# Spreading each batch's residual, layer-norm and routing tail over the following units of the attention pipeline

A Trainium2 kernel in raw Bass, reviewed for correctness before it was run.

## The reference

~~~python
import numpy as np
import jax
import jax.numpy as jnp
def _softmax(x, axis=-1):
    return jax.nn.softmax(x, axis=axis)
def _gelu(x):
    return jax.nn.gelu(x, approximate=True)
def _silu(x):
    return jax.nn.silu(x)
def _sigmoid(x):
    return jax.nn.sigmoid(x)
def _layernorm(x, axis=-1, eps=1e-05):
    m = jnp.mean(x, axis=axis, keepdims=True)
    v = jnp.var(x, axis=axis, keepdims=True)
    return (x - m) / jnp.sqrt(v + eps)
def _scatter_add(tgt, idx, src, axis=0):
    return tgt.at[idx].add(src)
def _segment_sum(src, seg, n):
    return jax.ops.segment_sum(src, seg, n)
kernel_name = 'mk_seq_postln_d1_jaxref_r4_78abd4'
def setup_inputs(seed: int=0):
    np.random.seed(seed)
    _w = jnp.asarray
    def _L0_attn_setup():
        import jax, jax.numpy as jnp
        import numpy as np
        N_HEAD = 16
        LATENT = 32
        def _rotate_half(x):
            xe = x[..., ::2]
            xo = x[..., 1::2]
            return jnp.stack((-xo, xe), axis=-1).reshape(x.shape)
        def _rope_tables(T, latent_dim, dtype):
            inv_freq = 1.0 / 10000.0 ** (jnp.arange(0, latent_dim, 2, dtype=jnp.float32) / latent_dim)
            t = jnp.arange(T, dtype=jnp.float32)
            freqs = jnp.outer(t, inv_freq)
            cos = jnp.repeat(jnp.cos(freqs), 2, axis=-1)[:, :latent_dim]
            sin = jnp.repeat(jnp.sin(freqs), 2, axis=-1)[:, :latent_dim]
            return (cos.astype(dtype), sin.astype(dtype))
        key = jax.random.key(seed)
        ks = jax.random.split(key, 14)
        C = 256
        hd = C // N_HEAD
        L = LATENT
        s = 0.02
        return {'x': jax.random.normal(ks[0], (4, 512, C), jnp.float32), 'c_attn_w': jax.random.normal(ks[1], (3 * C, C), jnp.float32) * s, 'c_attn_b': jnp.zeros((3 * C,), jnp.float32), 'q2l_w': jax.random.normal(ks[2], (L, hd), jnp.float32) * s, 'q2l_b': jnp.zeros((L,), jnp.float32), 'kv2l_w': jax.random.normal(ks[3], (L, hd), jnp.float32) * s, 'kv2l_b': jnp.zeros((L,), jnp.float32), 'l2o_w': jax.random.normal(ks[4], (hd, L), jnp.float32) * s, 'l2o_b': jnp.zeros((hd,), jnp.float32), 'wqk_w': jax.random.normal(ks[5], (L, L), jnp.float32) * s, 'wqk_b': jnp.zeros((L,), jnp.float32), 'cproj_w': jax.random.normal(ks[6], (C, C), jnp.float32) * s, 'cproj_b': jnp.zeros((C,), jnp.float32)}
    _L0_attn_in = _L0_attn_setup()
    def _L0_ffn_setup():
        import jax, jax.numpy as jnp
        import numpy as np
        DIM = 256
        E = 8
        K = 2
        EPS = 1e-05
        def _ln(x, g, b):
            mu = jnp.mean(x, axis=-1, keepdims=True)
            var = jnp.mean(jnp.square(x - mu), axis=-1, keepdims=True)
            return (x - mu) * jax.lax.rsqrt(var + EPS) * g + b
        key = jax.random.key(seed)
        ks = jax.random.split(key, 8)
        H = 2 * DIM
        s_in = 1.0 / np.sqrt(DIM)
        s_h = 1.0 / np.sqrt(H)
        return {'x': jax.random.normal(ks[0], (2, 512, DIM), dtype=jnp.float32), 'gate_w': jax.random.uniform(ks[1], (DIM, E), minval=-s_in, maxval=s_in, dtype=jnp.float32), 'w1': jax.random.uniform(ks[2], (E, DIM, H), minval=-s_in, maxval=s_in, dtype=jnp.float32), 'b1': jax.random.uniform(ks[3], (E, H), minval=-s_in, maxval=s_in, dtype=jnp.float32), 'ln1_g': jnp.ones((E, H), dtype=jnp.float32), 'ln1_b': jnp.zeros((E, H), dtype=jnp.float32), 'w2': jax.random.uniform(ks[4], (E, H, DIM), minval=-s_h, maxval=s_h, dtype=jnp.float32), 'b2': jax.random.uniform(ks[5], (E, DIM), minval=-s_h, maxval=s_h, dtype=jnp.float32), 'ln_g': jnp.ones((DIM,), dtype=jnp.float32), 'ln_b': jnp.zeros((DIM,), dtype=jnp.float32)}
    _L0_ffn_in = _L0_ffn_setup()
    _d = {'L0_attn_x': _L0_attn_in['x'], 'L0_attn_c_attn_w': _L0_attn_in['c_attn_w'], 'L0_attn_c_attn_b': _L0_attn_in['c_attn_b'], 'L0_attn_q2l_w': _L0_attn_in['q2l_w'], 'L0_attn_q2l_b': _L0_attn_in['q2l_b'], 'L0_attn_kv2l_w': _L0_attn_in['kv2l_w'], 'L0_attn_kv2l_b': _L0_attn_in['kv2l_b'], 'L0_attn_l2o_w': _L0_attn_in['l2o_w'], 'L0_attn_l2o_b': _L0_attn_in['l2o_b'], 'L0_attn_wqk_w': _L0_attn_in['wqk_w'], 'L0_attn_wqk_b': _L0_attn_in['wqk_b'], 'L0_attn_cproj_w': _L0_attn_in['cproj_w'], 'L0_attn_cproj_b': _L0_attn_in['cproj_b'], 'L0_ffn_gate_w': _L0_ffn_in['gate_w'], 'L0_ffn_w1': _L0_ffn_in['w1'], 'L0_ffn_b1': _L0_ffn_in['b1'], 'L0_ffn_ln1_g': _L0_ffn_in['ln1_g'], 'L0_ffn_ln1_b': _L0_ffn_in['ln1_b'], 'L0_ffn_w2': _L0_ffn_in['w2'], 'L0_ffn_b2': _L0_ffn_in['b2'], 'L0_ffn_ln_g': _L0_ffn_in['ln_g'], 'L0_ffn_ln_b': _L0_ffn_in['ln_b']}
    _x0 = _d['L0_attn_x']
    _d['L0_attn_x'] = jax.random.normal(jax.random.fold_in(jax.random.key(seed), 1), (8, 1024, 256), dtype=_x0.dtype)
    del _x0
    return _d
def reference(L0_attn_x, L0_attn_c_attn_w, L0_attn_c_attn_b, L0_attn_q2l_w, L0_attn_q2l_b, L0_attn_kv2l_w, L0_attn_kv2l_b, L0_attn_l2o_w, L0_attn_l2o_b, L0_attn_wqk_w, L0_attn_wqk_b, L0_attn_cproj_w, L0_attn_cproj_b, L0_ffn_gate_w, L0_ffn_w1, L0_ffn_b1, L0_ffn_ln1_g, L0_ffn_ln1_b, L0_ffn_w2, L0_ffn_b2, L0_ffn_ln_g, L0_ffn_ln_b):
    def _L0_attn_ref(x, c_attn_w, c_attn_b, q2l_w, q2l_b, kv2l_w, kv2l_b, l2o_w, l2o_b, wqk_w, wqk_b, cproj_w, cproj_b):
        import jax, jax.numpy as jnp
        import numpy as np
        N_HEAD = 16
        LATENT = 32
        def _rotate_half(x):
            xe = x[..., ::2]
            xo = x[..., 1::2]
            return jnp.stack((-xo, xe), axis=-1).reshape(x.shape)
        def _rope_tables(T, latent_dim, dtype):
            inv_freq = 1.0 / 10000.0 ** (jnp.arange(0, latent_dim, 2, dtype=jnp.float32) / latent_dim)
            t = jnp.arange(T, dtype=jnp.float32)
            freqs = jnp.outer(t, inv_freq)
            cos = jnp.repeat(jnp.cos(freqs), 2, axis=-1)[:, :latent_dim]
            sin = jnp.repeat(jnp.sin(freqs), 2, axis=-1)[:, :latent_dim]
            return (cos.astype(dtype), sin.astype(dtype))
        B, T, C = x.shape
        H = N_HEAD
        hd = C // H
        L = q2l_w.shape[0]
        qkv = x @ c_attn_w.T + c_attn_b
        q, k, v = jnp.split(qkv, 3, axis=2)
        def heads(t):
            return t.reshape(B, T, H, hd).transpose(0, 2, 1, 3)
        q, k, v = (heads(q), heads(k), heads(v))
        q_lat = q @ q2l_w.T + q2l_b
        k_lat = k @ kv2l_w.T + kv2l_b
        v_lat = v @ kv2l_w.T + kv2l_b
        cos, sin = _rope_tables(T, L, x.dtype)
        cos = cos[None, None]
        sin = sin[None, None]
        q_lat = q_lat * cos + _rotate_half(q_lat) * sin
        k_lat = k_lat * cos + _rotate_half(k_lat) * sin
        q_for_k = q_lat @ wqk_w.T + wqk_b
        att = jnp.einsum('bhql,bhkl->bhqk', q_for_k, k_lat) * L ** (-0.5)
        causal = jnp.tril(jnp.ones((T, T), dtype=bool))
        att = jnp.where(causal[None, None], att, -jnp.inf)
        att = jax.nn.softmax(att, axis=-1)
        y_lat = jnp.einsum('bhqk,bhkl->bhql', att, v_lat)
        y = y_lat @ l2o_w.T + l2o_b
        y = y.transpose(0, 2, 1, 3).reshape(B, T, C)
        return y @ cproj_w.T + cproj_b
    def _L0_ffn_ref(x, gate_w, w1, b1, ln1_g, ln1_b, w2, b2, ln_g, ln_b):
        import jax, jax.numpy as jnp
        import numpy as np
        DIM = 256
        E = 8
        K = 2
        EPS = 1e-05
        def _ln(x, g, b):
            mu = jnp.mean(x, axis=-1, keepdims=True)
            var = jnp.mean(jnp.square(x - mu), axis=-1, keepdims=True)
            return (x - mu) * jax.lax.rsqrt(var + EPS) * g + b
        shape = x.shape
        xf = x.reshape(-1, shape[-1])
        gates = jax.nn.softmax(xf @ gate_w, axis=-1)
        topw, topi = jax.lax.top_k(gates, K)
        topw = topw / jnp.sum(topw, axis=-1, keepdims=True)
        combine = jnp.sum(topw[:, :, None] * jax.nn.one_hot(topi, E, dtype=xf.dtype), axis=1)
        h = jnp.einsum('td,edh->teh', xf, w1) + b1
        h = _ln(h, ln1_g, ln1_b)
        h = jax.nn.gelu(h, approximate=False)
        y = jnp.einsum('teh,ehd->ted', h, w2) + b2
        out = jnp.einsum('ted,te->td', y, combine)
        out = _ln(out + xf, ln_g, ln_b)
        return out.reshape(shape)
    x = L0_attn_x
    x = _layernorm(x + _L0_attn_ref(x, L0_attn_c_attn_w, L0_attn_c_attn_b, L0_attn_q2l_w, L0_attn_q2l_b, L0_attn_kv2l_w, L0_attn_kv2l_b, L0_attn_l2o_w, L0_attn_l2o_b, L0_attn_wqk_w, L0_attn_wqk_b, L0_attn_cproj_w, L0_attn_cproj_b), axis=-1)
    x = _layernorm(x + _L0_ffn_ref(x, L0_ffn_gate_w, L0_ffn_w1, L0_ffn_b1, L0_ffn_ln1_g, L0_ffn_ln1_b, L0_ffn_w2, L0_ffn_b2, L0_ffn_ln_g, L0_ffn_ln_b), axis=-1)
    return x
_drawn_inputs = setup_inputs
def setup_inputs(seed=0):
    import zlib
    import numpy as np
    out = dict(_drawn_inputs(seed))
    spreads = {'L0_attn_c_attn_b': (0.0, 0.8),
     'L0_attn_q2l_b': (0.0, 0.8),
     'L0_attn_kv2l_b': (0.0, 0.8),
     'L0_attn_l2o_b': (0.0, 0.1),
     'L0_attn_wqk_b': (0.0, 0.8),
     'L0_attn_cproj_b': (0.0, 0.1),
     'L0_ffn_ln1_g': (1.0, 0.2),
     'L0_ffn_ln1_b': (0.0, 0.569),
     'L0_ffn_ln_g': (1.0, 0.2),
     'L0_ffn_ln_b': (0.0, 0.1)}
    factors = {'L0_attn_c_attn_w': 8.0,
     'L0_attn_q2l_w': 8.0,
     'L0_attn_kv2l_w': 8.0,
     'L0_attn_l2o_w': 7.786,
     'L0_attn_wqk_w': 8.0,
     'L0_ffn_b1': 6.037,
     'L0_ffn_b2': 5.949}
    for name, (base, spread) in spreads.items():
        noise = np.random.default_rng([zlib.crc32(name.encode()), seed]).standard_normal(out[name].shape)
        drawn = base * np.exp(spread * noise) if base else spread * noise
        out[name] = jnp.asarray(drawn.astype(out[name].dtype))
    for name, factor in factors.items():
        out[name] = (out[name] * factor).astype(out[name].dtype)
    return out
~~~

## The kernel before

This version passed the check below.

Parts that the change does not touch are left out, as marked.

~~~python
from contextlib import ExitStack
import numpy as np
import concourse.bass as bass
from concourse import mybir
F32, F32R, BF16 = mybir.dt.float32, mybir.dt.float32r, mybir.dt.bfloat16
I32, U32 = mybir.dt.int32, mybir.dt.uint32
ACT = mybir.ActivationFunctionType
ALU = mybir.AluOpType
AX_X = mybir.AxisListType.X
P = 128
B, T, C = 8, 1024, 256
NH, HD, L = 16, 16, 32
HG = P // L
GROUPS = NH // HG
KC = C // P
TB = T // P
HALF = 512
E, H = 8, 512
FC = H // P
TILES = B * TB
MAX_TILES = 2 * TILES + E
HALF_TILES = MAX_TILES // 2
CAP = B * T + P
ROWS = E * CAP + E * P
CG = 4
BF16_BITS = ("mask", "before", "ones")
EPS = 1e-5
NEG = -1e30
STEPS = [(0, (0, 1)), (0, (2, 3)), (1, (0, 1)), (1, (2, 3)), (1, (4, 5)), (1, (6, 7))]
DIAG_STEPS = (0, 1, 4, 5)
UNITS = GROUPS * B
VW = HD + 1
def weight_phase(nc, dram, wts, consts, lat_dram, token_of_row, xs):
    with ExitStack() as ctx:
        sb = lambda name, shape, dt=F32: ctx.enter_context(nc.sbuf_tensor(name, shape, dt))
        sem = lambda name: ctx.enter_context(nc.semaphore(name))
# ... lines 37 to 52 left out
        lat_ps = [ctx.enter_context(nc.psum_tensor(f"lat_ps{i}", [P, HALF], F32)) for i in range(4)]
        vo_ps = [ctx.enter_context(nc.psum_tensor(f"vo_ps{i}", [P, HALF], F32)) for i in range(2)]
        m_ps = ctx.enter_context(nc.psum_tensor("m_ps", [P, HALF], F32))
        b_ps = ctx.enter_context(nc.psum_tensor("b_ps", [P, HALF], F32))
# ... lines 57 to 90 left out
        def _(pe):
# ... lines 92 to 119 left out
            for i in range(2):
                last = nc.tensor.matmul(m_ps[:, 0:C], vo_b[:, i, :], wts["cproj"][:, i, :], start=i == 0, stop=i == 1)
            last.then_inc(products_done, 1)
        @block.vector
        def _(dve):
            dve.wait_ge(products_done, 1)
            nc.vector.tensor_copy(vo_m[:], m_ps[:, 0:P]).then_inc(m_copied, 1)
            nc.vector.tensor_scalar(wts["wqk"][:], wqk_raw[:], L ** -0.5, None, ALU.mult)
            nc.vector.tensor_scalar(wts["q_bias"][:], qb_raw[:], L ** -0.5, None, ALU.mult)
            for kc in range(KC):
                for side in range(2):
# ... lines 131 to 140 left out
            nc.vector.tensor_scalar(vo_b[:].rearrange("p i c -> p (i c)"), b_ps[:, 2 * P:4 * P], lo_b[:, 0:1], None,
                                    ALU.add).then_inc(vo_b_ready, 1)
            for kc in range(KC):
                nc.vector.tensor_copy(wts["vo_hi"][:, kc, :], vo_ps[kc][:, 0:C]).then_inc(vo_hi_ready, 1)
            dve.wait_ge(vo_hi_ready, KC)
            for kc in range(KC):
                nc.vector.tensor_tensor(wts["vo_lo"][:, kc, :], vo_ps[kc][:, 0:C],
                                        wts["vo_hi"][:, kc, :].bitcast(F32), ALU.subtract)
            dve.wait_ge(x_loaded, 16 * KC)
            for kc in range(KC):
                nc.vector.tensor_copy(xs["hi"][:, kc, :], x_raw[kc][:]).then_inc(x_split, 1)
            for kc in range(KC):
                dve.wait_ge(x_split, kc + 1)
                nc.vector.tensor_tensor(xs["lo"][:, kc, :], x_raw[kc][:], xs["hi"][:, kc, :].bitcast(F32),
                                        ALU.subtract).then_inc(x_split, 1)
            for side in range(2):
                nc.vector.tensor_scalar(wts["lat_bias"][:, side, :], b_ps[:, GROUPS * side:GROUPS * side + GROUPS],
                                        lat_b[:, side:side + 1], None, ALU.add)
            dve.wait_ge(products_done, 2 * KC + 3)
            nc.vector.tensor_tensor(wts["z_bias"][:], m_ps[:, 0:C], cproj_b[:], ALU.add).then_inc(split, 1)
            dve.wait_ge(split, 1)
            dve.wait_ge(x_split, 2 * KC)
PLACES = {
    "B": (0, 0),     "LAT": (-53.5, 0), "Uq": (-50.25, 0.875), "SWAPq": (-49.25, 0), "ROPEq": (-45, 0), "WQ": (-41.5, 1.625),
    "QL": (-41, 1.125), "STACKq": (-32.25, 0.875), "Uk": (-43.75, 0.625), "SWAPk": (-43, 0), "ROPEk": (-37.25, 0.5),
    "KH": (-34.75, 1.75), "KL": (-33.75, 1.875), "STACKk": (-29.75, 6.375), "S": (-27.75, 22.375), "MT": (-4.5, 0),
    "MD": (-3.25, 0), "PV": (5.25, 2), "OE": (11.5, 15.625), "PACK": (24.75, 0), "RCP": (28.75, 0), "INV": (31.25, 0),
    "Y": (36.5, 0), "X": (-60.75, 2.5), "V": (-23.5, 1.5), "RES": (4.5, 0), "ZB": (10.75, 0), "C": (39.5, 1),
    "NORM": (43.5, 0), "NX": (49.25, 0.75), "ZT": (53.5, 1.5), "G": (54.5, 1.5), "STORE": (68.25, 0),
    "R": (66.5, 0.375), "CNT": (72.25, 0.375), "SCAT": (77, 3.5)}
LAGS = {"sync": {}, "tensor": {}, "scalar": {}, "vector": {}, "gpsimd": {}}
def attention_phase(nc, dram, wts, consts, xs, lat_dram, inv_dram, x1_dram, token_of_row, routes, tail, attention,
                    ffn):
    with ExitStack() as ctx:
        sb = lambda name, shape, dt=F32: attention.enter_context(nc.sbuf_tensor(name, shape, dt))
        sem = lambda name: ctx.enter_context(nc.semaphore(name))
        lat_w = sb("lat_w", [P, KC, 2, 2, P], F32R)
        x_raw, x_hi, x_lo = xs["raw"], xs["hi"], xs["lo"]
        u = [sb(f"u{s}", [P, T]) for s in range(2)]
        u_rot = [sb(f"u_rot{s}", [P, T]) for s in range(2)]
        hi = u_rot
        q_stack = [sb("q_stack_a", [3 * L + 2, 2, HG, HALF], F32R), sb("q_stack_b", [3 * L + 2, 3, HG, HALF], F32R)]
        k_stack = sb("k_stack", [3 * L + 2, 2, HG, T], F32R)
        v_ones = sb("v_ones", [P, 2, TB, NH, VW])
        probs = sb("probs", [P, 2, HG, 2 * HALF])
        neg_part = sb("neg_part", [P, 2, HG * TB // 2])
        neg_max = sb("neg_max", [P, 2, HG * TB])
        max_hi = sb("max_hi", [HG * TB, P], F32R)
        max_lo = sb("max_lo", [HG * TB, P], F32R)
        o_sb, sums, inv, inv_rep, y_T = (tail[k] for k in ("o_sb", "sums", "inv", "inv_rep", "y_T"))
        z, z_T, z_stats, z_mv, z_ve, z_rstd = (tail[k] for k in ("z", "z_T", "z_stats", "z_mv", "z_ve", "z_rstd"))
        half, logits, rank, base = (tail[k] for k in ("half", "logits", "rank", "base"))
        before, ones, chosen, first, second = (tail[k] for k in ("before", "ones", "chosen", "first", "second"))
        top, best, slot_f, slot, ids_f, ids = (tail[k] for k in ("top", "best", "slot_f", "slot", "ids_f", "ids"))
        flat = lambda m: m.rearrange("p t e -> p (t e)")
        over_tiles = lambda m: m.unsqueeze(2).to_broadcast([P, TB, E])
        over_experts = lambda m: m[:].unsqueeze(1).to_broadcast([P, TB, E])
        ring = [ctx.enter_context(nc.psum_tensor(f"ring{i}", [P, HALF], F32)) for i in range(4)]
        sc = [attention.enter_context(nc.psum_tensor(f"scores_T{i}", [P, HALF], F32)) for i in range(3)]
        o_ps = attention.enter_context(nc.psum_tensor("o_ps", [P, HALF], F32))
        x_loaded, x_hi_ready, x_lo_ready = sem("x_loaded"), sem("x_hi_ready"), sem("x_lo_ready")
        lat_loaded, res_loaded = sem("lat_loaded"), sem("res_loaded")
        ring_full = sem("ring_full")
        u_ready = [sem("u_ready_q"), sem("u_ready_k")]
# ... lines 205 to 215 left out
        inv_kept, inv_spread, y_ready = sem("inv_kept"), sem("inv_spread"), sem("y_ready")
        z_biased, z_ready, stats_ready, mv_ready = sem("z_biased"), sem("z_ready"), sem("stats_ready"), sem("mv_ready")
        ve_ready, rstd_ready, x1_ready, x1_stored = sem("ve_ready"), sem("rstd_ready"), sem("x1_ready"), sem("x1_stored")
        z_T_ready, logits_ready, tables = sem("z_T_ready"), sem("logits_ready"), sem("tables")
        routed, chosen_set, scattered = sem("routed"), sem("chosen_set"), sem("scattered")
        def step_blocks(s):
            c, pair = STEPS[s]
            blocks = [(kb, max(HALF * c, P * kb), HALF * (c + 1) - max(HALF * c, P * kb)) for kb in pair]
            return c, [(kb, q0, w, slice(HALF - w, HALF) if j == 0 else slice(HALF, HALF + w))
                       for j, (kb, q0, w) in enumerate(blocks)]
        row_parts = [(h, qb, 0) for qb in range(TB) for h in range(HG)]
        row_parts += [(h, qb, 1) for qb in range(4, TB) for h in range(HG)]
        s_place = {it: i for i, it in enumerate(row_parts)}
        s_cost = [150 + min(HALF, P * (qb + 1) - HALF * part) for _, qb, part in row_parts]
        s_share = [sum(s_cost[:i]) / sum(s_cost) for i in range(len(row_parts))]
        row_buf = lambda n, part: n % (2, 3)[part]
        diag_place = {(s, h): HG * i + h for i, s in enumerate(DIAG_STEPS) for h in range(HG)}
        def unit_items(n):
            b, g = n // GROUPS, n % GROUPS
            at = [(HG * s + h + j * PLACES["B"][1], ("B", n, s, h, j)) for s in range(6) for h in range(HG) for j in range(2)]
            def put(name, *items):
                first, pace = PLACES[name]
                at.extend((first + pace * i, it) for i, it in enumerate(items))
            put("LAT", ("LAT", n))
            for side, letter in enumerate("qk"):
                put("U" + letter, ("U", n, side, 0), ("U", n, side, 1))
                put("SWAP" + letter, ("SWAP", n, side))
                put("ROPE" + letter, *[("ROPE", n, side, *x) for x in ((0, 0), (0, 1), (1, 0), (0, 2), (1, 1), (1, 2))])
                put("STACK" + letter, ("STACK", n, side, 0), ("STACK", n, side, 1))
            put("WQ", ("WQ", n, 0), ("WQ", n, 1))
            put("QL", ("QL", n, 0), ("QL", n, 1))
            put("KH", ("KH", n, 0), ("KH", n, 1))
            put("KL", ("KL", n, 0), ("KL", n, 1))
            first, width = PLACES["S"]
            at += [(first + width * s_share[i], ("S", n) + it) for i, it in enumerate(row_parts)]
            put("MT", ("MT", n))
            put("MD", ("MD", n))
            put("PV", *[("PV", n, s, j) for s in range(6) for j in range(2)])
            put("OE", ("OE", n, 0), ("OE", n, 1))
            put("PACK", ("PACK", n))
            put("RCP", ("RCP", n))
            put("INV", ("INV", n))
            if n % 2:
                put("Y", ("Y", n))
            if g == 0 and b:
                put("X", *[("X", b, kc) for kc in range(KC)])
            if g == 0:
                put("V", *[("V", b, i) for i in range(TB // 2)])
            if g == 2:
                put("RES", ("RES", b))
                put("ZB", ("ZB", b))
            if g == GROUPS - 1:
                for name in ("C", "NX", "G"):
                    put(name, *[(name, b, tb) for tb in range(TB)])
                first, pace = PLACES["ZT"]
                ahead = 1 if b == B - 1 else 0
                at += [(first - ahead + pace * tb, ("ZT", b, tb)) for tb in range(TB)]
                put("NORM", ("NORM", b))
                put("STORE", ("STORE", b))
                put("R", *[("R", b, i) for i in range(R_STEPS)])
                put("CNT", ("CNT", b))
                put("SCAT", *[("SCAT", b, k, tb) for k in range(2) for tb in range(TB)])
            if n == 0:
                at.append((-25, ("TABLES", 0)))
            return [(24 * n + place, it) for place, it in at]
        def is_late(it):
            return (it[0] == "Y" and it[1] == UNITS - 1
                    or it[0] in ("C", "NORM", "NX", "ZT", "G", "STORE", "R", "CNT", "SCAT") and it[1] == B - 1)
        R_STEPS, R_CHOSEN, R_COUNTED = 22, 12, 15
        placed = [p for n in range(UNITS) for p in unit_items(n)]
        late = [it for _, it in sorted(placed, key=lambda p: p[0]) if is_late(it)]
        def order_of(engine):
            lag = LAGS[engine]
            return [it for _, it in sorted(placed, key=lambda p: p[0] + lag.get(p[1][0], 0)) if not is_late(it)]
        main = {engine: order_of(engine) for engine in LAGS}
        items = main["tensor"] + late
        RING = ("S", "U", "WQ", "MT", "C", "ZT", "G", "V", "CNT")
        ring_place = {it: i for i, it in enumerate(it for it in items if it[0] in RING)}
        def freed(it):
# ... lines 295 to 303 left out
            if kind == "V":
                return v_ready, TB // 2 * it[1] + it[2] + 1
            if kind == "CNT":
                return routed, R_STEPS * it[1] + R_COUNTED
            signal = {"C": z_ready, "ZT": z_T_ready, "G": logits_ready}[kind]
            return signal, TB * it[1] + it[2] + 1
        ring_users = sorted(ring_place, key=lambda it: ring_place[it])
        def sync_items(sp, items):
            for it in items:
# ... lines 313 to 331 left out
                elif kind == "STACK":
                    side, part = it[2:]
                    cols = slice(HALF * part, HALF * part + HALF)
                    sp.wait_ge((q_lo_ready, k_lo_ready)[side], 2 * n + part + 1)
                    held = n - (3 if side == 0 and part == 1 else 2)
                    if held >= 0:
                        sp.wait_ge(sc_full, 48 * held + ((16, 48), (32, 48))[side][part])
                    dst = q_stack[part][:, row_buf(n, part)] if side == 0 else k_stack[:, n % 2, :, cols]
                    for i, src in enumerate(((hi[0], hi[0], u[0]), (hi[1], u[1], hi[1]))[side]):
                        sp.dma_start(dst[i:3 * L:3].bitcast(F32), src[:, cols]).then_inc(stacked[side][part], 16)
# ... lines 342 to 357 left out
                elif kind == "INV":
# ... lines 359 to 364 left out
                    sp.dma_start(inv_rep[row:row + P // 2, :],
                                 inv_dram[n].unsqueeze(1).to_broadcast([HG, HD, T])).then_inc(inv_spread, 16)
                elif kind == "RES":
                    if n:
                        sp.wait_ge(x1_stored, 16 * n)
                        sp.wait_ge(logits_ready, TB * n)
                    sp.dma_start(z[:], dram["x"][n].rearrange("(tb p) c -> p tb c", p=P)).then_inc(res_loaded, 16)
                elif kind == "STORE":
                    sp.wait_ge(x1_ready, TB * n + TB)
# ... lines 374 to 490 left out
        def scalar_items(act, items):
            for it in items:
# ... lines 493 to 514 left out
                elif kind == "WQ":
                    cols = slice(HALF * it[2], HALF * it[2] + HALF)
                    act.wait_ge(ring_full, place + 1)
                    nc.scalar.activation(hi[0][:, cols].bitcast(F32R), src[:], ACT.Identity,
                                         bias=wts["q_bias"][:, 0:1]).then_inc(q_hi_ready, 1)
                elif kind == "KH":
                    cols = slice(HALF * it[2], HALF * it[2] + HALF)
# ... lines 522 to 561 left out
        def route_step(b, i):
# ... lines 563 to 595 left out
            if i == 16:
                return nc.vector.tensor_reduce(slot_f[:, 0, :], first[:], AX_X, ALU.add)
            if i == 17:
                return nc.vector.tensor_tensor(second[:], second[:], pos[:], ALU.mult)
            if i == 18:
                return nc.vector.tensor_reduce(slot_f[:, 1, :], second[:], AX_X, ALU.add)
            if i == 19:
                return nc.vector.tensor_copy(slot[:], slot_f[:])
            if i == 20:
                return nc.vector.tensor_copy(ids[:], ids_f[:])
            return nc.vector.tensor_scalar(ids_f[:], ids_f[:], float(T), None, ALU.add)
        def vector_items(dve, items):
            for it in items:
# ... lines 609 to 612 left out
                if kind == "X":
                    kc = it[2]
                    done = KC * (n - 1) + kc + 1
                    dve.wait_ge(x_loaded, 16 * done)
                    if kc == 0:
                        dve.wait_ge(u_ready[1], 2 * GROUPS * n)
                    nc.vector.tensor_copy(x_hi[:, kc, :], x_raw[:]).then_inc(x_hi_ready, 1)
                    dve.wait_ge(x_hi_ready, done)
                    nc.vector.tensor_tensor(x_lo[:, kc, :], x_raw[:], x_hi[:, kc, :].bitcast(F32),
                                            ALU.subtract).then_inc(x_lo_ready, 1)
                elif kind == "ROPE" and n == 0 and it[2] == 1:
                    rope_step(dve, nc.vector, n, *it[2:])
                elif kind == "QL":
# ... lines 626 to 629 left out
                    nc.vector.scalar_tensor_tensor(out=u[0][:, cols].bitcast(F32R), in0=src[:],
                                                   scalar=wts["q_bias"][:, 0:1], in1=hi[0][:, cols],
                                                   op0=ALU.add, op1=ALU.subtract).then_inc(q_lo_ready, 1)
                elif kind == "KL":
                    part = it[2]
# ... lines 635 to 638 left out
                elif kind == "S":
# ... lines 640 to 644 left out
                    if qb >= 4 and part == 0:
                        nc.vector.tensor_reduce(neg_part[:, n % 2, part_col], src[:], AX_X, ALU.max,
                                                negate=True).then_inc(max_taken, 1)
                    else:
                        if part == 1:
                            dve.wait_ge(max_taken, 48 * n + s_place[h, qb, 0] + 1)
                        nc.vector.tensor_tensor_reduce(
                            out=src[:, 0:w], in0=src[:, 0:w], in1=consts["mask"][:, HALF - w:HALF], scale=-1.0,
                            scalar=neg_part[:, n % 2, part_col] if part else -NEG, op0=ALU.add, op1=ALU.min,
                            accum_out=neg_max[:, n % 2, col]).then_inc(max_taken, 1)
                elif kind == "MT":
                    dve.wait_ge(max_hi_ready, n + 1)
                    nc.vector.tensor_tensor(max_lo[:], src[0:HG * TB, 0:P], max_hi[:].bitcast(F32),
                                            ALU.subtract).then_inc(max_lo_ready, 1)
                elif kind == "RCP":
                    dve.wait_ge(sums_loaded, 16 * n + 16)
                    if n:
                        dve.wait_ge(inv_kept, 16 * n)
                    nc.vector.reciprocal(inv[:], sums[:]).then_inc(inv_ready, 1)
                elif kind == "C":
                    tb = it[2]
                    done = TB * n + tb + 1
                    dve.wait_ge(ring_full, place + 1)
                    if tb == 0:
                        dve.wait_ge(z_biased, n + 1)
                    nc.vector.tensor_tensor(z[:, tb, :], src[:, 0:C], z[:, tb, :], ALU.add).then_inc(z_ready, 1)
                    dve.wait_ge(z_ready, done)
                    nc.vector.bn_stats(z_stats[:, tb, :], z[:, tb, :]).then_inc(stats_ready, 1)
                    dve.wait_ge(stats_ready, done)
                    nc.vector.bn_aggr(z_mv[:, tb, :], z_stats[:, tb, :]).then_inc(mv_ready, 1)
                elif kind == "NX":
                    tb = it[2]
                    if tb == 0:
                        dve.wait_ge(rstd_ready, n + 1)
                    nc.vector.tensor_scalar(z[:, tb, :], z[:, tb, :], z_mv[:, tb, 0:1], z_rstd[:, tb:tb + 1],
                                            ALU.subtract, ALU.mult).then_inc(x1_ready, 1)
                elif kind == "G":
                    tb = it[2]
                    dve.wait_ge(ring_full, place + 1)
                    if tb == 0 and n:
                        dve.wait_ge(routed, R_STEPS * n)
                    nc.vector.tensor_copy(logits[:, tb, :], src[:, 0:E]).then_inc(logits_ready, 1)
                elif kind == "R":
                    i = it[2]
                    if i == 0:
                        dve.wait_ge(logits_ready, TB * n + TB)
                        if n == 0:
                            dve.wait_ge(tables, 80)
                    else:
                        dve.wait_ge(routed, R_STEPS * n + i)
                    if i == 11 and n == 0:
                        dve.wait_ge(chosen_set, 1)
                    if i == 13:
                        dve.wait_ge(ring_full, ring_place["CNT", n] + 1)
                    if i == 19 and n:
                        dve.wait_ge(scattered, 16 * 2 * TB * n)
# ... lines 701 to 707 left out
        def rope_step(engine, ops, n, s, part, op):
            cols = slice(HALF * part, HALF * part + HALF)
            done = 2 * n + part + 1
            if op == 0:
                engine.wait_ge(rot_loaded[s], 32 * n + 32)
                ops.tensor_tensor(u[s][:, cols], u[s][:, cols], consts["cos"][:, cols],
                                  ALU.mult).then_inc(cos_done[s], 1)
            elif op == 1:
                ops.tensor_tensor(u_rot[s][:, cols], u_rot[s][:, cols], consts["sin"][:, cols],
                                  ALU.mult).then_inc(sin_done[s], 1)
            else:
                engine.wait_ge(cos_done[s], done)
                engine.wait_ge(sin_done[s], done)
                ops.tensor_tensor(u[s][:, cols], u[s][:, cols], u_rot[s][:, cols],
                                  ALU.add).then_inc(rope_done[s], 1)
        def gpsimd_items(pool, items, zero):
            for it in items:
                kind, n = it[:2]
                if kind == "ROPE":
                    if n or it[2] == 0:
                        rope_step(pool, nc.gpsimd, n, *it[2:])
                elif kind == "B":
                    s, h, j = it[2:]
                    if s in DIAG_STEPS and j == 1:
                        w = step_blocks(s)[1][0][2]
                        pool.wait_ge(exp_done, 2 * (24 * n + HG * s + h + 1))
                        both = probs[:, s % 2, h, HALF - w:HALF + w].rearrange("p (j q) -> p j q", j=2)[:, :, 0:P]
                        nc.gpsimd.affine_select(both, both, [[0, 2], [1, P]], ALU.is_ge, zero, base=0,
                                                channel_multiplier=-1).then_inc(kept, 1)
                elif kind == "Y":
                    pool.wait_ge(inv_spread, 16 * n + 16)
                    pool.wait_ge(packed, 64 * n + 64)
                    pair = n % GROUPS // 2
                    nc.gpsimd.tensor_tensor(y_T[:, pair, :], y_T[:, pair, :], inv_rep[:], ALU.mult).then_inc(y_ready, 1)
                elif kind == "ZB":
                    pool.wait_ge(res_loaded, 16 * n + 16)
                    nc.gpsimd.tensor_tensor(z[:], z[:], wts["z_bias"][:].unsqueeze(1).to_broadcast([P, TB, C]),
                                            ALU.add).then_inc(z_biased, 1)
                elif kind == "NORM":
                    pool.wait_ge(mv_ready, TB * n + TB)
                    nc.gpsimd.tensor_scalar(z_ve[:], z_mv[:, :, 1], EPS, None, ALU.add).then_inc(ve_ready, 1)
                    pool.wait_ge(ve_ready, n + 1)
                    nc.gpsimd.tensor_tensor(z_rstd[:], z_ve[:], half[:], ALU.pow).then_inc(rstd_ready, 1)
                elif kind == "W":
                    pool.wait_ge(w_hi_ready, hi_order.index(n) + 1)
                    w, e = parts[n]
                    lo = experts[w + "_lo"][:, e, :]
                    nc.gpsimd.tensor_tensor(lo, lo.bitcast(F32), experts[w + "_hi"][:, e, :].bitcast(F32),
                                            ALU.subtract).then_inc(w_lo2_ready, 1)
                elif kind == "SCAT":
                    k, tb = it[2:]
                    if k == 0 and tb == 0:
                        pool.wait_ge(routed, R_STEPS * n + R_STEPS)
                    nc.gpsimd.indirect_dma_start(
                        token_of_row, bass.IndirectOffsetOnAxis(slot[:, k, tb:tb + 1], 0),
                        ids[:, k, tb, :], None).then_inc(scattered, 16)
        with nc.Block() as block:
            @block.sync
            def _(sp):
# ... lines 767 to 774 left out
            def _(dve):
# ... lines 776 to 778 left out
                vector_items(dve, main["vector"])
            @block.gpsimd
            def _(pool):
                nc.gpsimd.memset(half[:], -0.5).then_inc(half_set, 1)
                pool.wait_ge(half_set, 1)
                nc.gpsimd.memset(k_stack[3 * L:3 * L + 2, :, :, :].bitcast(F32), 1.0).then_inc(consts_set, 1)
                pool.wait_ge(consts_set, 3)
                gpsimd_items(pool, main["gpsimd"], pool.to_reg(0.0))
        attention.close()
        experts = expert_weights(ffn, nc, routes)
        scratch = ctx.enter_context(ExitStack())
        sb = lambda name, shape, dt=F32: scratch.enter_context(nc.sbuf_tensor(name, shape, dt))
# ... lines 791 to 803 left out
        b_zeroed, b_split, b_kept = sem("b_zeroed"), sem("b_split"), sem("b_kept")
        table_step, diff_exp, done = sem("table_step"), sem("diff_exp"), sem("route_done")
        table_loads = [(limit, "limit"), (slot_no, "slot_no"), (tile_row, "tile_row"),
                       (base0, "base"), (rows2, "rows2")]
        weights = lambda a, b: [("W", w) for w in range(a, b)]
        zt_at, c_end = late.index(("ZT", B - 1, 0)), late.index(("C", B - 1, TB - 1)) + 1
        hi_order = (10, 0, 11, 1, 12, 2, 3, 13, 14, 4, 15, 5, 6, 7, 8, 9)
        g_at = late.index(("G", B - 1, 0))
        late_act = late[:zt_at] + [("W", w) for w in hi_order[:TB]] + [
            x for it in late[zt_at:] for x in ((it, ("W", hi_order[TB + it[2]])) if it[0] == "ZT" else (it,))]
        late_dve = late[c_end:g_at] + weights(0, 2) + [
            x for it in late[g_at:] for x in ((it, ("W", 2 + it[2])) if it[0] == "G" else (it,))]
        norm_at, scat_at = late.index(("NORM", B - 1)), late.index(("SCAT", B - 1, 0, 0))
        late_pool = (late[:norm_at] + weights(10, 13) + late[norm_at:scat_at] + weights(13, len(parts)) + late[scat_at:])
        with nc.Block() as block:
            @block.sync
            def _(sp):
# ... lines 821 to 824 left out
                for name in ("ln1_g", "ln1_b"):
                    sp.dma_start(experts[name][:], dram[name]).then_inc(ln1_loaded, 16)
                sp.dma_start(experts["b1"][:], dram["b1"].unsqueeze(0).to_broadcast([P, E, H])).then_inc(ln1_loaded, 16)
                sp.wait_ge(b_zeroed, 1)
                sp.wait_ge(b_split, 1)
# ... lines 830 to 846 left out
            def _(dve):
# ... lines 848 to 886 left out
                nc.vector.tensor_tensor(routes["weight"][:, 1, :], routes["weight"][:, 0, :], w_tmp[:],
                                        ALU.mult).then_inc(done, 1)
                dve.wait_ge(w_lo_ready, 10)
                dve.wait_ge(done, 1)
            @block.gpsimd
            def _(pool):
                gpsimd_items(pool, late_pool, None)
                pool.wait_ge(w_lo2_ready, len(parts) - 10)
                pool.wait_ge(scattered, 16 * 2 * TILES)
    return experts
def expert_weights(ctx, nc, routes):
    sb = lambda name, shape, dt=F32: ctx.enter_context(nc.sbuf_tensor(name, shape, dt))
# ... lines 899 to 903 left out
def expert_phase(nc, experts, routes, tail, x1_rows, token_of_row, y_rows):
    with ExitStack() as ctx:
        sb = lambda name, shape, dt=F32: ctx.enter_context(nc.sbuf_tensor(name, shape, dt))
        sem = lambda name: ctx.enter_context(nc.semaphore(name))
# ... lines 908 to 919 left out
        ps = lambda name: [ctx.enter_context(nc.psum_tensor(f"{name}{a}", [P, HALF], F32)) for a in range(2)]
# ... lines 921 to 935 left out
        @block.gpsimd
        def _(pool):
            pool.wait_ge(half_set, 1)
            for k in range(-6, MAX_TILES + 2):
                if tile(k + 6):
                    j = k + 6
                    pool.wait_ge(tok_loaded[j % 4], 16 * (j // 4 + 1))
                    if j >= 4:
                        pool.wait_ge(xt_full, j - 3)
                    nc.gpsimd.indirect_dma_start(x_in[j % 4], None, x1_rows,
                                                 bass.IndirectOffsetOnAxis(tok[:, j % 16, 0:1], 0)
                                                 ).then_inc(x_in_loaded[j % 4], 16)
                if tile(k + 2):
                    j = k + 2
                    pool.wait_ge(ve_done, j + 1)
                    nc.gpsimd.tensor_tensor(h_rstd[j % 2][:], h_ve[j % 2][:], routes["minus_half"][:],
                                            ALU.pow).then_inc(rstd_done, 1)
                if tile(k - 2):
                    j = k - 2
                    pool.wait_ge(y_ready, j + 1)
                    nc.gpsimd.indirect_dma_start(y_rows, bass.IndirectOffsetOnAxis(tok[:, j % 16, 1:2], 0),
                                                 y_out[j % 4], None).then_inc(y_stored[j % 4], 16)
            for a in range(4):
                pool.wait_ge(y_stored[a], 16 * (MAX_TILES // 4))
        @block.sync
        def _(sp):
# ... lines 962 to 1050 left out
        def _(dve):
# ... lines 1052 to 1057 left out
            for k in range(-4, MAX_TILES):
# ... lines 1059 to 1064 left out
                if tile(k + 2):
# ... lines 1066 to 1070 left out
                    nc.vector.tensor_tensor(h_norm[j % 3][:], h_ps[j % 2][:], experts["b1"][:, bass.ds(e, 1), :],
                                            ALU.add).then_inc(h_added, 1)
                if tile(k + 1):
                    j = k + 1
# ... lines 1075 to 1079 left out
                if tile(k + 2):
# ... lines 1081 to 1085 left out
                    dve.wait_ge(mv_done, j + 1)
                    nc.vector.tensor_scalar(h_ve[j % 2][:], h_mv[j % 2][:, 1:2], EPS, None, ALU.add).then_inc(ve_done, 1)
                if tile(k):
                    split_g(k, 1)
def combine_phase(nc, dram, routes, x1_dram, y_rows, out):
    with ExitStack() as ctx:
        sb = lambda name, shape, dt=F32: ctx.enter_context(nc.sbuf_tensor(name, shape, dt))
        sem = lambda name: ctx.enter_context(nc.semaphore(name))
# ... lines 1094 to 1108 left out
        f_ps = [[ctx.enter_context(nc.psum_tensor(f"f_ps{a}_{i}", [P, HALF], F32)) for i in range(CG // 2)]
                for a in range(3)]
        xb_ps = [ctx.enter_context(nc.psum_tensor(f"xb_ps{i}", [P, HALF], F32)) for i in range(CG // 2)]
# ... lines 1112 to 1170 left out
        def _(dve):
            def first(n):
                moments(0, n, lambda t: f(n, t), mixed)
            def moments(i, n, src, signal):
# ... lines 1175 to 1181 left out
                dve.wait_ge(mv_done[i], CG * n + CG)
                nc.vector.tensor_scalar(ve[:, i, :], mv[:, i, d, :, 1], EPS, None, ALU.add).then_inc(ve_done[i], 1)
            def invert(i, n):
                dve.wait_ge(sd_done[i], n + 1)
# ... lines 1186 to 1192 left out
                nc.vector.scalar_tensor_tensor(out=rstd[:, i, n % 2, :], in0=err[:, i, :], scalar=1.5,
                                               in1=guess[:, i, :], op0=ALU.add, op1=ALU.mult).then_inc(rstd_done[i], 1)
            def second(n):
                d = n % 2
# ... lines 1197 to 1201 left out
                for t in range(CG):
                    dve.wait_ge(scaled, CG * n + t + 1)
                    nc.vector.scalar_tensor_tensor(out=v[d][:, t, :], in0=v[d][:, t, :],
                                                   scalar=rstd[:, 0, d, t:t + 1], in1=xb(t),
                                                   op0=ALU.mult, op1=ALU.add).then_inc(v_done, 1)
                moments(1, n, lambda t: v[d][:, t, :], v_done)
            def third(n):
# ... lines 1209 to 1261 left out
def tail_buffers(ctx, nc):
    sb = lambda name, shape, dt=F32: ctx.enter_context(nc.sbuf_tensor(name, shape, dt))
# ... lines 1264 to 1275 left out
def attention_weights(ctx, nc, routes, tail):
    sb = lambda name, shape, dt=F32: ctx.enter_context(nc.sbuf_tensor(name, shape, dt))
# ... lines 1278 to 1284 left out
def build(nc, dram, out):
    dram = {k: ap.bitcast(BF16) if k in BF16_BITS else ap for k, ap in dram.items()}
    x1 = nc.dram_tensor("x1", (B, T, C), F32).ap()
    token_of_row = nc.dram_tensor("token_of_row", (ROWS, 2), I32).ap()
    y_rows = nc.dram_tensor("y_rows", (2 * B * T + ROWS, C), F32).ap()
    lat = nc.dram_tensor("lat_split", (GROUPS, P, KC, 2, 2, P), F32).ap()
    inv = nc.dram_tensor("inv_sums", (UNITS, HG, T), F32).ap()
    with ExitStack() as ctx:
        sb = lambda name, shape, dt=F32: ctx.enter_context(nc.sbuf_tensor(name, shape, dt))
# ... lines 1294 to 1326 left out
def rope_tables():
# ... lines 1328 to 1330 left out
    sin = np.repeat(np.sin(freq), 2, axis=1).T * np.tile(np.array([-1, 1], np.float32), L // 2)[:, None]
# ... lines 1332 to 1340 left out
def layouts(i):
# ... lines 1342 to 1352 left out
    d = {
# ... lines 1354 to 1360 left out
        "kvb_rep": rows(np.repeat(np.tile(a["L0_attn_kv2l_b"], 8)[:, None], P, 1)),
        "lo_b": np.tile(a["L0_attn_l2o_b"], 8)[:, None],
# ... lines 1363 to 1369 left out
def kernel(**inputs):
# ... lines 1371 to 1374 left out
    dram = {k: nc.dram_tensor("in_" + k, v.shape, mybir.dt.from_np(v.dtype), kind="ExternalInput").ap()
            for k, v in arrays.items()}
    out = nc.dram_tensor("out", (B, T, C), F32, kind="ExternalOutput").ap()
# ... lines 1378 to 1381 left out
~~~

## The change

The per-batch tail (residual load, bias add, projection, layer norm, transposes, gate logits, store, routing, scatter) used to run mostly as a burst on VectorE and TensorE soon after a batch's last attention unit. The change gives its items wider paces so they interleave with the next batch's attention work, and moves the residual load and bias add later to match. The bias add is split into one instruction per token tile so that projection tile `tb` waits only for its own bias. The last batch has no work to hide under, so `LAST_TAIL` keeps its earlier compact schedule.

~~~diff
--- before.py
+++ after.py
@@ -164,10 +164,13 @@
     "B": (0, 0),     "LAT": (-53.5, 0), "Uq": (-50.25, 0.875), "SWAPq": (-49.25, 0), "ROPEq": (-45, 0), "WQ": (-41.5, 1.625),
     "QL": (-41, 1.125), "STACKq": (-32.25, 0.875), "Uk": (-43.75, 0.625), "SWAPk": (-43, 0), "ROPEk": (-37.25, 0.5),
     "KH": (-34.75, 1.75), "KL": (-33.75, 1.875), "STACKk": (-29.75, 6.375), "S": (-27.75, 22.375), "MT": (-4.5, 0),
     "MD": (-3.25, 0), "PV": (5.25, 2), "OE": (11.5, 15.625), "PACK": (24.75, 0), "RCP": (28.75, 0), "INV": (31.25, 0),
-    "Y": (36.5, 0), "X": (-60.75, 2.5), "V": (-23.5, 1.5), "RES": (4.5, 0), "ZB": (10.75, 0), "C": (39.5, 1),
-    "NORM": (43.5, 0), "NX": (49.25, 0.75), "ZT": (53.5, 1.5), "G": (54.5, 1.5), "STORE": (68.25, 0),
+    "Y": (36.5, 0), "X": (-60.75, 2.5), "V": (-23.5, 1.5), "RES": (34.5, 0), "ZB": (43.25, 2.75), "C": (40.5, 3.25),
+    "NORM": (67.5, 0), "NX": (69.25, 3.5), "ZT": (72.5, 3.5), "G": (74.5, 3.5), "STORE": (96.5, 0),
+    "R": (100.5, 0.375), "CNT": (106.25, 0.375), "SCAT": (111, 3.5)}
+LAST_TAIL = {
+    "C": (39.5, 1), "NORM": (43.5, 0), "NX": (49.25, 0.75), "ZT": (52.5, 1.5), "G": (54.5, 1.5), "STORE": (68.25, 0),
     "R": (66.5, 0.375), "CNT": (72.25, 0.375), "SCAT": (77, 3.5)}
 LAGS = {"sync": {}, "tensor": {}, "scalar": {}, "vector": {}, "gpsimd": {}}
 def attention_phase(nc, dram, wts, consts, xs, lat_dram, inv_dram, x1_dram, token_of_row, routes, tail, attention,
                     ffn):
@@ -233,9 +236,9 @@
         def unit_items(n):
             b, g = n // GROUPS, n % GROUPS
             at = [(HG * s + h + j * PLACES["B"][1], ("B", n, s, h, j)) for s in range(6) for h in range(HG) for j in range(2)]
             def put(name, *items):
-                first, pace = PLACES[name]
+                first, pace = LAST_TAIL.get(name, PLACES[name]) if b == B - 1 else PLACES[name]
                 at.extend((first + pace * i, it) for i, it in enumerate(items))
             put("LAT", ("LAT", n))
             for side, letter in enumerate("qk"):
                 put("U" + letter, ("U", n, side, 0), ("U", n, side, 1))
@@ -262,15 +265,12 @@
             if g == 0:
                 put("V", *[("V", b, i) for i in range(TB // 2)])
             if g == 2:
                 put("RES", ("RES", b))
-                put("ZB", ("ZB", b))
+                put("ZB", *[("ZB", b, tb) for tb in range(TB)])
             if g == GROUPS - 1:
-                for name in ("C", "NX", "G"):
+                for name in ("C", "NX", "ZT", "G"):
                     put(name, *[(name, b, tb) for tb in range(TB)])
-                first, pace = PLACES["ZT"]
-                ahead = 1 if b == B - 1 else 0
-                at += [(first - ahead + pace * tb, ("ZT", b, tb)) for tb in range(TB)]
                 put("NORM", ("NORM", b))
                 put("STORE", ("STORE", b))
                 put("R", *[("R", b, i) for i in range(R_STEPS)])
                 put("CNT", ("CNT", b))
@@ -664,10 +664,9 @@
                 elif kind == "C":
                     tb = it[2]
                     done = TB * n + tb + 1
                     dve.wait_ge(ring_full, place + 1)
-                    if tb == 0:
-                        dve.wait_ge(z_biased, n + 1)
+                    dve.wait_ge(z_biased, done)
                     nc.vector.tensor_tensor(z[:, tb, :], src[:, 0:C], z[:, tb, :], ALU.add).then_inc(z_ready, 1)
                     dve.wait_ge(z_ready, done)
                     nc.vector.bn_stats(z_stats[:, tb, :], z[:, tb, :]).then_inc(stats_ready, 1)
                     dve.wait_ge(stats_ready, done)
@@ -739,11 +738,12 @@
                     pool.wait_ge(packed, 64 * n + 64)
                     pair = n % GROUPS // 2
                     nc.gpsimd.tensor_tensor(y_T[:, pair, :], y_T[:, pair, :], inv_rep[:], ALU.mult).then_inc(y_ready, 1)
                 elif kind == "ZB":
-                    pool.wait_ge(res_loaded, 16 * n + 16)
-                    nc.gpsimd.tensor_tensor(z[:], z[:], wts["z_bias"][:].unsqueeze(1).to_broadcast([P, TB, C]),
-                                            ALU.add).then_inc(z_biased, 1)
+                    tb = it[2]
+                    if tb == 0:
+                        pool.wait_ge(res_loaded, 16 * n + 16)
+                    nc.gpsimd.tensor_tensor(z[:, tb, :], z[:, tb, :], wts["z_bias"][:], ALU.add).then_inc(z_biased, 1)
                 elif kind == "NORM":
                     pool.wait_ge(mv_ready, TB * n + TB)
                     nc.gpsimd.tensor_scalar(z_ve[:], z_mv[:, :, 1], EPS, None, ALU.add).then_inc(ve_ready, 1)
                     pool.wait_ge(ve_ready, n + 1)
~~~

## The check

The check is the build for the chip, then a run in the instruction-level simulator with its race detector on. The run must end, and the outputs must be finite and agree with the reference within bounds. The ways it can end:

A. it passes
B. a data race: two accesses to the same memory (SBUF, PSUM or DRAM) that nothing orders, a PSUM bank conflict among them
C. a semaphore race: a wait that different increments can meet, or an increment or clear that is not ordered with a wait and can change what the wait sees
D. deadlock or hang: instructions wait on each other for ever, whether the build finds the cycle, the simulator stops, or the run times out
E. NaN or inf turns up in an output or on the way
F. wrong values: finite, but they differ from the reference by more than the check allows
G. a read of memory that was never written or still holds another tile's data, or an access out of bounds
H. the build refuses the kernel: no space, an operand or instruction that the hardware rules do not allow, or a check of the builder such as low-precision accumulation
I. the chip stops the program with an error

## The review, before the run

Positions below are relative to 96·b. Unit 4b+k starts at 24·k, each engine runs its items in position order, and `LAGS` is empty.

**Semaphore counts.** `z_biased` now rises once per tile, eight per batch. C waits `dve.wait_ge(z_biased, done)` with `done = TB*n+tb+1`, which matches. The wait on `res_loaded` only at `tb == 0` is enough, because Pool is in order and one DMA fills all of `z`.

**z reuse.** STORE(b) is at 168.5, the last G at 171 and RES(b+1) at 178.5. RES waits `x1_stored` and `logits_ready`, which cover the store and the transposes. ZB(b+1) runs from 187.25 to 206.5 and C(b+1) starts at 208.5. Safe.

**Statistics.** NORM at 139.5 follows the last C at 135.25. NX starts at 141.25, NX(b) precedes C(b+1) on VectorE, and the `z_biased` wait of C(b+1) reaches back to NX(b) through ZB's wait on `res_loaded`, RES's on `x1_stored` and STORE's on `x1_ready`. Safe.

**ZT, G and routing.** ZT and G still alternate. R step 13 (177.375) waits for CNT on TensorE (178.25). S items there are about 0.58 apart, so at most two lie between, and four ring banks absorb them. SCAT(b) ends at 235.5, before R step 19 of b+1 at 275.6. Safe.

**Last batch.** `LAST_TAIL` reproduces the old numbers, including ZT at 52.5 (53.5 less one), so the late lists keep their order.

**Shapes.** `z[:, tb, :]` and `wts["z_bias"][:]` are both [P, C]. There is no new dtype or PSUM use.

**y_T: the least trusted place.** C reads the packed heads in `y_T`. Y uses `pair = n % GROUPS // 2`, so there is no copy per batch: unit 4b+4 packs into the same pair 0 that C(b) reads. PACK(4b+4) stands at 96+24.75 = 120.75.

- Before, C(b) ran 111.5 to 118.5, entirely ahead of that PACK.
- Now `"C": (40.5, 3.25)` places C(b) at 112.5, 115.75, 119, 122.25, 125.5, 128.75, 132 and 135.25. Five of the eight tiles come after PACK(4b+4).

PACK's body is not shown. Its place among the sync items, just ahead of INV, suggests that SyncE issues it. It must not overwrite `y_T` before C(b,7) has read it, and the style elsewhere (RES on `logits_ready`, RCP on `inv_kept`, STACK on `sc_full`) makes an explicit wait likely, such as `z_ready` reaching 8(b+1). With that wait SyncE stops at 120.75 until C(b,7), and VectorE cannot get there:

- RCP(4b+4) is on VectorE at 124.75 and does `dve.wait_ge(sums_loaded, 16 * n + 16)`. Those sums most likely come from PACK's own DMAs. C(b,4) to C(b,7) lie behind RCP on VectorE.
- Even if the sums were loaded ahead of the wait, SWAPk(4b+7) at 125 is behind PACK on SyncE. The k-side ROPE waits `rot_loaded`, and KL(4b+7, 0) needs that result on VectorE at 134.25, one place before C(b,7) at 135.25.
- Waiting on the C matmul instead of `z_ready` does not help if RCP stalls. VectorE stops freeing S items, and the four ring banks fill long before TensorE reaches 135.25.

So SyncE waits for VectorE and VectorE waits for SyncE. This first occurs at b = 0 with PACK of unit 4.

If PACK has no explicit wait, the old order was implied through TensorE. PV of unit 4b+4 ends at 123.25, after the old last C at 118.5, and OE and then PACK follow that PV. C(b,4) to C(b,7) now fall after 123.25, so that implied order is gone. PACK's write to `y_T` would then race with the projection reads.

A pass would need the hidden PACK to avoid pair 0 while C(b) is open. The indexing in Y rules that out.

Chances: A 9%, B 17%, C 1%, D 69%, E 0.5%, F 2%, G 0.5%, H 0.5%, I 0.5%.

Forecast: D

## The result

The version deadlocked.

~~~text
DeadlockException: Deadlock detected!
simulate(): machine quiescent with 12 timeline(s) still parked — deadlock:
  core 0 I-12905: parked on SemWait { wait: SyncWait { sync_type: semaphore, id: 116, ant_name: Some("ring_full"), wait_mode: sem_ge_imm, wait_value: Some(377), wait_reg: None }, receive_overhead_ns: 8 }
  core 0 I-12907: parked on DeviceAcquire { device: Engine { engine: Activation, component: WAIT_STAGE }, role: OTHER, parts: DeviceParts { mask: 65535, mode: 0 } }
  core 0 I-12909: parked on DeviceAcquire { device: Engine { engine: Activation, component: WAIT_STAGE }, role: OTHER, parts: DeviceParts { mask: 65535, mode: 0 } }
  core 0 I-12911: parked on DeviceAcquire { device: Engine { engine: Activation, component: WAIT_STAGE }, role: OTHER, parts: DeviceParts { mask: 65535, mode: 0 } }
  core 0 I-17417: parked on SemWait { wait: SyncWait { sync_type: semaphore, id: 148, ant_name: Some("sums_loaded"), wait_mode: sem_ge_imm, wait_value: Some(80), wait_reg: None }, receive_overhead_ns: 11 }
  core 0 I-21910: parked on SemWait { wait: SyncWait { sync_type: semaphore, id: 143, ant_name: Some("exp_done"), wait_mode: sem_ge_imm, wait_value: Some(256), wait_reg: None }, receive_overhead_ns: 35 }
  core 0 I-21912: parked on DeviceAcquire { device: Engine { engine: Pool, component: WAIT_STAGE }, role: OTHER, parts: DeviceParts { mask: 65535, mode: 0 } }
  core 0 I-21913: parked on DeviceAcquire { device: Engine { engine: Pool, component: WAIT_STAGE }, role: OTHER, parts: DeviceParts { mask: 65535, mode: 0 } }
  core 0 I-21915: parked on DeviceAcquire { device: Engine { engine: Pool, component: WAIT_STAGE }, role: OTHER, parts: DeviceParts { mask: 65535, mode: 0 } }
  core 0 I-21917: parked on DeviceAcquire { device: Engine { engine: Pool, component: WAIT_STAGE }, role: OTHER, parts: DeviceParts { mask: 65535, mode: 0 } }
  core 0 I-3550: parked on SemWait { wait: SyncWait { sync_type: semaphore, id: 138, ant_name: Some("max_taken"), wait_mode: sem_ge_imm, wait_value: Some(309), wait_reg: None }, receive_overhead_ns: 12 }
  core 0 I-463: parked on SemWait { wait: SyncWait { sync_type: semaphore, id: 154, ant_name: Some("z_ready"), wait_mode: sem_ge_imm, wait_value: Some(8), wait_reg: None }, receive_overhead_ns: 0 }
  Core 0: DVE waits for SP, SP waits for DVE.
  Core 0: DVE is stuck at I-17417 (EventSemaphore, just before kernel.py:663): sums_loaded (Sem148) is 64 and must be >= 80. SP I-463 (DMACopy, kernel.py:353) would add 16, but SP is stuck at it; 27 more instructions would add to it.
[cut]
~~~

## The repair

A later version passed the same check. Against the failing version:

~~~diff
--- before.py
+++ after.py
@@ -159,21 +159,21 @@
             dve.wait_ge(products_done, 2 * KC + 3)
             nc.vector.tensor_tensor(wts["z_bias"][:], m_ps[:, 0:C], cproj_b[:], ALU.add).then_inc(split, 1)
             dve.wait_ge(split, 1)
             dve.wait_ge(x_split, 2 * KC)
 PLACES = {
     "B": (0, 0),     "LAT": (-53.5, 0), "Uq": (-50.25, 0.875), "SWAPq": (-49.25, 0), "ROPEq": (-45, 0), "WQ": (-41.5, 1.625),
     "QL": (-41, 1.125), "STACKq": (-32.25, 0.875), "Uk": (-43.75, 0.625), "SWAPk": (-43, 0), "ROPEk": (-37.25, 0.5),
     "KH": (-34.75, 1.75), "KL": (-33.75, 1.875), "STACKk": (-29.75, 6.375), "S": (-27.75, 22.375), "MT": (-4.5, 0),
     "MD": (-3.25, 0), "PV": (5.25, 2), "OE": (11.5, 15.625), "PACK": (24.75, 0), "RCP": (28.75, 0), "INV": (31.25, 0),
-    "Y": (36.5, 0), "X": (-60.75, 2.5), "V": (-23.5, 1.5), "RES": (34.5, 0), "ZB": (43.25, 2.75), "C": (40.5, 3.25),
-    "NORM": (67.5, 0), "NX": (69.25, 3.5), "ZT": (72.5, 3.5), "G": (74.5, 3.5), "STORE": (96.5, 0),
-    "R": (100.5, 0.375), "CNT": (106.25, 0.375), "SCAT": (111, 3.5)}
+    "Y": (36.5, 0), "X": (-60.75, 2.5), "V": (-23.5, 1.5), "RES": (20.5, 0), "ZB": (30.25, 3.5), "C": (39.5, 1),
+    "NORM": (49.5, 0), "NX": (52.25, 4), "ZT": (56.5, 4), "G": (58.5, 4), "STORE": (82.5, 0),
+    "R": (88.5, 0.375), "CNT": (94.25, 0.375), "SCAT": (99, 3.5)}
 LAST_TAIL = {
     "C": (39.5, 1), "NORM": (43.5, 0), "NX": (49.25, 0.75), "ZT": (52.5, 1.5), "G": (54.5, 1.5), "STORE": (68.25, 0),
     "R": (66.5, 0.375), "CNT": (72.25, 0.375), "SCAT": (77, 3.5)}
 LAGS = {"sync": {}, "tensor": {}, "scalar": {}, "vector": {}, "gpsimd": {}}
 def attention_phase(nc, dram, wts, consts, xs, lat_dram, inv_dram, x1_dram, token_of_row, routes, tail, attention,
                     ffn):
     with ExitStack() as ctx:
         sb = lambda name, shape, dt=F32: attention.enter_context(nc.sbuf_tensor(name, shape, dt))
         sem = lambda name: ctx.enter_context(nc.semaphore(name))
~~~

## Why

**The two engines.** On VectorE, the RCP branch does `dve.wait_ge(sums_loaded, 16 * n + 16)`. The message gives a wait for 80, so n = 4, the first unit of batch 1. Line 663 is the `nc.vector.reciprocal` of that branch, counted from the hunk header that places `elif kind == "C":` at 664.

On SyncE, I-463 at line 353 would add the missing 16. Line 353 is in the left-out block just ahead of the INV branch. `sums_loaded` stands at 64 and 27 more instructions would add to it. With 32 units that is one such DMA per unit, so I-463 belongs to unit 4. Its item is almost certainly PACK, although the body is not printed. I-463 itself is parked on `z_ready` reaching 8, which needs all eight C items of batch 0.

**VectorE's order.** C belongs to unit 4b+3. The failing `"C": (40.5, 3.25)` places C(0, tb) at 72 + 40.5 + 3.25·tb:
- 112.5, 115.75, 119 and 122.25 for tb 0 to 3;
- 125.5, 128.75, 132 and 135.25 for tb 4 to 7.

RCP(4) stands at 96 + 28.75 = 124.75. `LAGS` is empty, so VectorE reaches RCP(4) after C(0,3) and before C(0,4). Each C item waits for its own `z_ready` increment, so `z_ready` is 4 when VectorE arrives there.

**The cycle.** In code order VectorE waits at RCP(4), with C(0,4) to C(0,7) behind that wait. SyncE waits at unit 4's sums DMA for `z_ready` 8, which only those four items can raise. VectorE needs that same DMA for `sums_loaded` 80. Neither can move.

Other waits are consistent with engines that stalled behind these two. Pool's `exp_done` 256 is the B item of unit 5, s = 1, h = 3, at position 127.

The change created the cycle by pacing alone. Before it, C at (39.5, 1) ran from 111.5 to 118.5, entirely ahead of RCP(4). `y_T` has no copy per batch (`pair = n % GROUPS // 2`). That is the likely reason for the `z_ready` wait, but the hidden lines do not confirm it.

**The repair.** `"C": (39.5, 1)` removes the fault. C(0,7) moves back to 118.5, ahead of PACK(4) at 120.75 and RCP(4) at 124.75. `z_ready` can then reach 8 before VectorE waits for the sums. The repair diff touches nothing but positions, so SyncE's wait still stands. This cures the order and does not silence the check. The offsets are the same for batches 0 to 6; batch 7 takes C from `LAST_TAIL`.

The other moved entries, RES, ZB, NORM, NX, ZT, G, STORE, R, CNT and SCAT, retime the rest of the tail. They do not take part in this cycle:
- The failing ZB(0,7) is at 110.5, already before the restored C(0,0) at 111.5.
- The failing NORM(0) at 139.5 still follows the last C.

By these positions, restoring C alone should be enough. That is not run. The change's per-tile ZB split and the wait `dve.wait_ge(z_biased, done)` stay in the passing version, so they are not at fault.

**Not settled.** The left-out lines would show the name of the item at line 353 and the purpose of its `z_ready` wait. The evidence also does not show whether the other retimed entries are needed once C is restored.

## On a chip

Yes: it would hang on a chip too, because the cycle lies between two in-order instruction streams and their semaphore waits, not in a rule of the checker. This rests on the code, on the tool message (SyncE's `z_ready` wait is not in the printed lines) and on the Trainium skill's page "Debugging Trainium Hangs", which lists an unsatisfiable set of semaphore waits as a cause of kernel hangs; no chip run is shown.

## The review in hindsight

The review was right, in the letter and in the mechanism. The deciding step was to see that `y_T` is shared across batches and then to place C(b) against unit 4b+4: "Five of the eight tiles come after PACK(4b+4)". From there it inferred a hidden wait of `z_ready` reaching 8(b+1). It also found that "C(b,4) to C(b,7) lie behind RCP on VectorE". The run shows that wait, with value 8, and that RCP at n = 4.

Its first route, with the sums coming from the same SyncE item, is the one that occurred. The message shows the `z_ready` wait on the sums DMA itself, so the fallback route through SWAPk and KL was not needed. The hidden wait was marked as a guess and the race was kept as the alternative if it were missing, which suited the lines available. No real flaw shows.

## What to carry to other kernels

When a change only retimes work in a static schedule, merge the new positions with those of every other item on the same in-order engine, including items of the next batch or unit. For each wait, list the increments it needs and check that none of them stands behind another wait that cannot be met until this one is. Spreading a burst over a longer span can move its last items past a wait that depends on a consumer that counts all of them, as C(0,4) to C(0,7) moved past RCP(4) here. A buffer indexed without the batch number, such as `y_T`, tells where such a count is likely to be waiting.
